# A change to a kernel

A Trainium2 kernel in raw Bass. Each change is traced through the code before it is run; then its result is given, and at the end why.

## The inputs

From the reference program:

~~~python
kernel_name = 'mk_flamingo_gated_d2_seqx_r4_8895c2'
~~~

The reference program's inputs, by name, type and shape:

~~~text
x: float32 [16, 128, 512]
ctx_2048: float32 [16, 128, 512]
g_xattn: float32 [2]
g_ffn: float32 [2]
L0_xattn_Wh: float32 [4, 128, 128]
L0_xattn_wg_w: float32 [512, 512]
L0_xattn_wo_w: float32 [512, 512]
L0_xattn_gn_gamma: float32 [512]
L0_xattn_gn_beta: float32 [512]
L0_ffn_gate_w: float32 [512, 8]
L0_ffn_w1: float32 [8, 512, 256]
L0_ffn_b1: float32 [8, 256]
L0_ffn_w2: float32 [8, 256, 512]
L0_ffn_b2: float32 [8, 512]
L0_ffn_shared_w1: float32 [512, 512]
L0_ffn_shared_b1: float32 [512]
L0_ffn_shared_w2: float32 [512, 512]
L0_ffn_shared_b2: float32 [512]
L1_xattn_ln_w: float32 [512]
L1_xattn_ln_b: float32 [512]
L1_xattn_wq: float32 [2048, 512]
L1_xattn_wq_scale: float32 []
L1_xattn_q_in_scale: float32 [512]
L1_xattn_wqx: float32 [2048, 512]
L1_xattn_wqx_scale: float32 []
L1_xattn_qx_in_scale: float32 [512]
L1_xattn_wk: float32 [1024, 512]
L1_xattn_wk_scale: float32 []
L1_xattn_k_in_scale: float32 [512]
L1_xattn_wv: float32 [1024, 512]
L1_xattn_wv_scale: float32 []
L1_xattn_v_in_scale: float32 [512]
L1_xattn_w_kv_x: float32 [2048, 512]
L1_xattn_qln_w: float32 [128]
L1_xattn_qln_b: float32 [128]
L1_xattn_kln_w: float32 [128]
L1_xattn_kln_b: float32 [128]
L1_xattn_qxln_w: float32 [128]
L1_xattn_qxln_b: float32 [128]
L1_xattn_kxln_w: float32 [128]
L1_xattn_kxln_b: float32 [128]
L1_xattn_wproj: float32 [512, 4096]
L1_xattn_proj_w_scale: float32 []
L1_xattn_proj_in_scale: float32 []
L1_xattn_proj_smooth: float32 [4096]
L1_ffn_W_up: float32 [512, 512]
L1_ffn_W_down: float32 [512, 512]
L1_ffn_W_gate: float32 [8, 512]
L1_ffn_W_expert: float32 [512, 512]
~~~

## The kernel

This version passes the check below. Parts that the changes do not touch are left out, as marked.

~~~python
import numpy as np
import concourse.bass as bass
from concourse import mybir
from contextlib import ExitStack, contextmanager
FP32 = mybir.dt.float32
F32R = mybir.dt.float32r
BF16 = mybir.dt.bfloat16
F16 = mybir.dt.float16
I16 = mybir.dt.int16
U32 = mybir.dt.uint32
ALU = mybir.AluOpType
ACT = mybir.ActivationFunctionType
AX = mybir.AxisListType
P = 128
B = 16
D = 512
KT = D // P
C = 4
# ... lines 19 to 69 left out
class ReadyWeights:
# ... lines 71 to 79 left out
    def where(self, n):
        return divmod(self.first + n, KT)
    def load(self, sp, n):
        quarter, k = self.where(n)
# ... lines 84 to 89 left out
        quarter, k = self.where(n)
        for part, (ready, tile, stored) in enumerate(((self.hi_in, self.hi, self.hi_st),
                                                      (self.lo_in, self.lo[n % len(self.lo)], self.lo_st[n % 2]))):
# ... lines 93 to 113 left out
    def hi_part(self, act, n):
# ... lines 115 to 120 left out
        for _, a, b, f in self.SEGS:
            self.nc.scalar.activation(self.hi[:, a:b], rows[:, a:b], ACT.Copy,
                                      scale=self.env.wfac[:, f * KT + k:f * KT + k + 1])
        self.nc.scalar.activation(self.hi[:, self.PLAIN:], rows[:, self.PLAIN:], ACT.Copy).then_inc(self.hi_in, 1)
# ... lines 125 to 138 left out
class LateWeights(ReadyWeights):
    def at(self, i, delay):
        if not isinstance(i, int):
            return None
        n, rest = divmod(i - LATE_FIRST - delay, LATE_EVERY)
# ... lines 144 to 149 left out
        quarter, k = self.where(n)
# ... lines 151 to 154 left out
        quarter, k = self.where(n)
# ... lines 156 to 176 left out
    def hi_segs(self, act, n, segs):
# ... lines 178 to 182 left out
        for _, a, b, f in segs:
            self.nc.scalar.activation(self.hi[:, a:b], rows[:, a:b], ACT.Copy,
                                      scale=self.env.wfac[:, f * KT + k:f * KT + k + 1])
    def hi_plain(self, act, n):
        self.nc.scalar.activation(self.hi[:, self.PLAIN:], self.rows[n % 2][:, self.PLAIN:], ACT.Copy
# ... lines 188 to 199 left out
class Retention:
# ... lines 201 to 205 left out
        def at(name, kb, shape, dt=FP32):
# ... lines 207 to 312 left out
    def scalar(self, act):
# ... lines 314 to 319 left out
        def high(c):
            for k in range(KT):
                act.wait_ge(self.turned, c * KT + k + 1)
                nc.scalar.activation(self.hi[c % 2][:, k, :], bank[k][:], ACT.Copy).then_inc(self.hi_in, 1)
# ... lines 324 to 327 left out
        nc.scalar.activation(self.m[0][:], bank[7][:].rearrange("p (h n) -> p h n", h=KT), ACT.Copy
                             ).then_inc(self.m_split, 1)
        act.wait_ge(self.wg_in, 16)
        nc.scalar.activation(self.wg[0][:], self.wg_raw, ACT.Copy).then_inc(self.wg_hi, 1)
        high(0)
        roots_of(1)
        for c in range(C):
            for h in range(KT):
# ... lines 336 to 338 left out
                nc.scalar.activation(self.pT[:, h, :], bank[h][:], ACT.Copy).then_inc(self.p_sb, 1)
# ... lines 340 to 347 left out
            if c == 1:
                act.wait_ge(self.wo_in, 16)
                nc.scalar.activation(self.wo[0][:], self.wo_raw[:], ACT.Copy).then_inc(self.wo_hi, 1)
# ... lines 351 to 436 left out
class Values:
# ... lines 438 to 441 left out
        def at(name, kb, shape, dt=FP32):
# ... lines 443 to 540 left out
    def scalar(self, act):
        nc, env = self.nc, self.env
        bank = env.bank
        def scored(c):
            for h in range(KT):
# ... lines 546 to 548 left out
                nc.scalar.activation(self.uT[:, h, :], bank[h][:], ACT.Copy).then_inc(self.u_sb, 1)
        def headed(c):
            for j in range(J):
# ... lines 552 to 554 left out
                nc.scalar.activation(self.o_sb[:, j, :], bank[4 + j][:], ACT.Copy).then_inc(self.o_in, 1)
            act.wait_ge(self.eps_in, c + 1)
            nc.scalar.activation(self.sd[:], self.va[:], ACT.Sqrt).then_inc(self.root, 1)
        def turned(c):
# ... lines 559 to 564 left out
            for f in range(KT):
# ... lines 566 to 568 left out
                nc.scalar.activation(self.z_hi[c % 2][:, f, :], self.z[:, f, :], ACT.Copy).then_inc(self.hi_in, 1)
# ... lines 570 to 666 left out
class Route:
# ... lines 668 to 673 left out
    def place(self, nc, ctx, mem):
        self.gT = mem.at("r_gT", 164, [P, CW], F32R)
        self.b2 = mem.at("r_b2", 166, [P, D], F32R)
        self.tok_in, self.word_in, self.b1_in, self.b2_in, self.gT_in = (
            ctx.enter_context(nc.semaphore("r_" + n)) for n in ("tok_in", "word_in", "b1_in", "b2_in", "gT_in"))
# ... lines 679 to 684 left out
class Sorting:
    N = SLOTS_N
    def __init__(self, nc, env, ctx, mem, xT, route, units):
        self.nc, self.env, self.xT, self.route, self.units = nc, env, xT, route, units
        at = [78.0]
# ... lines 690 to 721 left out
        (self.wg_in, self.wg_hi, self.wg_lo, self.normed, self.turned, self.hi_in, self.lo_in,
         self.lps, self.lsb, self.tps, self.lg_in, self.dif_in, self.e1_in, self.made, self.pad_in, self.scan_in, self.sort_ps,
         self.at_in, self.b2_raw_in, self.b2_hi_in, self.g_in, self.gtp, self.steps, self.gate_steps,
         self.ve_in, self.rs_in) = (
             ctx.enter_context(nc.semaphore("r_" + n)) for n in (
# ... lines 727 to 755 left out
    def gate_high(self, act):
        act.wait_ge(self.wg_in, 16)
        self.nc.scalar.activation(self.wg[:], self.wg_raw[:], ACT.Copy).then_inc(self.wg_hi, 1)
# ... lines 759 to 777 left out
    def high(self, act, c):
        for k in range(KT):
            act.wait_ge(self.turned, c * KT + k + 1)
            self.nc.scalar.activation(self.xT[0][:, ck(c, k)], self.env.bank[k][:], ACT.Copy).then_inc(self.hi_in, 1)
# ... lines 782 to 857 left out
    def scalar(self, act):
        nc, env = self.nc, self.env
        def logits_out(c):
            act.wait_ge(self.lps, c + 1)
            nc.scalar.activation(self.lgT[:, c * CW:(c + 1) * CW], env.bank[4 + c % 2][:], ACT.Copy).then_inc(self.lsb, 1)
# ... lines 863 to 870 left out
        nc.scalar.activation(self.b2_hi[:], self.b2_raw[:], ACT.Copy).then_inc(self.b2_hi_in, 1)
    def gates_out(self, act):
        nc, env = self.nc, self.env
        act.wait_ge(self.gtp, 1)
        nc.scalar.activation(self.route.gT[:], env.bank[7][:], ACT.Copy).then_inc(self.route.gT_in, 1)
# ... lines 876 to 1027 left out
    def at(self, name, kb, shape, dt=FP32):
        return self.nc.alloc_sbuf_tensor_at(name, shape, dt, offset=self.base + int(kb * KB))
class UnitWeights:
    def __init__(self, nc, env, ctx, mem):
        self.nc, self.env = nc, env
        self.experts = mem.at("e_w", 88, [P, E * UW])
        self.raw = [mem.at(f"z_raw{i}", 72 + 8 * i, [P, UW]) for i in range(2)]
        self.hi = [mem.at(f"z_w_hi{i}", 64 + 32 * i, [P, UW], F32R) for i in range(2)]
        self.lo = [mem.at(f"z_w_lo{i}", 72 + 32 * i, [P, UW], F32R) for i in range(2)]
        self.experts_in, self.raw_in0, self.raw_in1, self.hi_in, self.lo_in = (
            ctx.enter_context(nc.semaphore("u_" + n)) for n in ("experts_in", "raw_in0", "raw_in1", "hi_in", "lo_in"))
    def load_expert(self, sp, u):
        sp.dma_start(self.experts[:, u * UW:(u + 1) * UW], self.env.dram["w_units"][u]).then_inc(self.experts_in, 16)
    def load_shared(self, sp, ready, u):
        sp.wait_ge(ready.lo_st[u], 16 * (ready.count // 2))
        sp.dma_start(self.raw[u][:], self.env.dram["w_units"][E + u]).then_inc((self.raw_in0, self.raw_in1)[u], 16)
    def hi_part(self, act, u):
        act.wait_ge((self.raw_in0, self.raw_in1)[u], 16)
        self.nc.scalar.activation(self.hi[u][:], self.raw[u][:], ACT.Copy).then_inc(self.hi_in, 1)
    def lo_part(self, dve, u):
        dve.wait_ge(self.hi_in, u + 1)
        self.nc.vector.tensor_tensor(self.lo[u][:], self.raw[u][:], self.hi[u][:].bitcast(FP32), ALU.subtract
# ... lines 1050 to 1055 left out
class Routed:
# ... lines 1057 to 1088 left out
    def base(self, s):
        group, digit = divmod(s, self.DIGITS)
# ... lines 1091 to 1139 left out
    def scalar(self, act):
        nc, env = self.nc, self.env
        def xT_out(s):
# ... lines 1143 to 1145 left out
            nc.scalar.activation(self.xT[s % 2][:].rearrange("p k n -> p (k n)"), env.bank[s % 2][:], ACT.Copy
# ... lines 1147 to 1157 left out
        def y_out(s):
# ... lines 1159 to 1161 left out
            nc.scalar.activation(self.y[s % 2][:], env.bank[6 + s % 2][:], ACT.Copy).then_inc(self.y_in, 1)
# ... lines 1163 to 1212 left out
class SharedAndQuantised:
    FS = 2 * HT
    def __init__(self, nc, env, ctx, mem, xT, units, hidden, ready, routed, n2, route):
        self.nc, self.env, self.xT, self.units, self.hid, self.ready, self.ro, self.route = (
            nc, env, xT, units, hidden, ready, routed, route)
        self.back = [mem.at(f"z_back{i}", 80 + 2 * i, [P, D]) for i in range(2 * J)]
        self.back_in = [ctx.enter_context(nc.semaphore(f"z_back_in{i}")) for i in range(2 * J)]
        self.comb = ctx.enter_context(nc.semaphore("z_comb"))
        self.xn = mem.at("z_xn", 136, [P, J, D])
        self.x3T = mem.at("z_x3T", 136, [P, KT, CW])
        self.y = [mem.at(f"z_y{i}", 144 + 4 * i, [P, 4 * CW], BF16) for i in range(2)]
        self.xs = [mem.at(f"z_xs{i}", 152 + 4 * i, [P, J, 4, P], F16) for i in range(2)]
        self.n2 = n2
        (self.h_ps, self.h_in, self.lo_in, self.y_ps, self.x_in, self.stats, self.chain, self.n2_in, self.normed,
         self.turned, self.copied, self.y_in, self.clamped, self.whole, self.q_in, stored0, stored1) = (
             ctx.enter_context(nc.semaphore("z_" + n)) for n in (
                 "h_ps", "h_in", "lo_in", "y_ps", "x_in", "stats", "chain", "n2_in", "normed", "turned", "copied",
                 "y_in", "clamped", "whole", "q_in", "stored0", "stored1"))
        self.stored = (stored0, stored1)
        pairs = tuple(zip(units.hi, units.lo))
        self.w1 = [[w[:, 0:KT * HU].rearrange("p (k n) -> p k n", k=KT) for w in pair] for pair in pairs]
        self.w2 = [[w[:, KT * HU:].rearrange("p (k n) -> p k n", k=HT) for w in pair] for pair in pairs]
    def hidden(self, pe, c, fs):
        nc, env = self.nc, self.env
        for f in fs:
            u, i = divmod(f, HT)
            if c == 0 and i == 0:
                pe.wait_ge(self.units.lo_in, u + 1)
            if c * self.FS + f >= 2:
                pe.wait_ge(self.h_in, c * self.FS + f - 1)
            else:
                pe.wait_ge(self.ro.xT_in, SLOTS_N)
            for k in range(KT):
                last = three_products(nc, env.bank[f % 2][:], self.w1[u][0][:, k, ramp(i)], self.w1[u][1][:, k, ramp(i)],
                                      self.xT[0][:, ck(c, k)], self.xT[1][:, ck_lo(c, k)], k == 0, k == KT - 1)
            last.then_inc(self.h_ps, 1)
    def outputs(self, pe, c):
        nc, env = self.nc, self.env
        for j in range(J):
            n = c * J + j
            if n >= 2:
                pe.wait_ge(self.x_in, n - 1)
            else:
                pe.wait_ge(self.ro.h_in, SLOTS_N)
            if c == 0 and j == 0:
                pe.wait_ge(self.route.b2_in, 1)
                pe.wait_ge(self.route.gT_in, 1)
            nc.tensor.matmul(env.bank[2 + j % 2][:], self.route.gT[32 * c:32 * c + 32, ramp(j)],
                             self.route.b2[32 * c:32 * c + 32, :], start=True, stop=False)
            for f in range(self.FS):
                u, i = divmod(f, HT)
                if j == 0:
                    pe.wait_ge(self.lo_in, c * self.FS + f + 1)
                last = three_products(nc, env.bank[2 + j % 2][:], self.hid.h_hi[u][:, i, ramp(j)],
                                      self.hid.h_lo[u][:, i, ramp(j)], self.w2[u][0][:, i, :], self.w2[u][1][:, i, :],
                                      False, f == self.FS - 1)
            last.then_inc(self.y_ps, 1)
    def turn(self, pe, c):
        nc, env = self.nc, self.env
        pe.wait_ge(self.normed, c * J + J)
        for k in range(KT):
            if c:
                pe.wait_ge(self.y_in, (c * KT - KT + k + 1) * 4)
            else:
                pe.wait_ge(self.ro.y_in, SLOTS_N)
            for j in range(J):
                last = nc.tensor.transpose(env.bank[4 + k][:, ramp(j)], self.xn[:, j, ramp(k)], env.ident[:])
            last.then_inc(self.turned, 1)
    def tensor(self, pe):
        self.hidden(pe, 0, range(self.FS))
        self.outputs(pe, 0)
        for c in range(1, C):
            self.hidden(pe, c, range(self.FS))
            self.turn(pe, c - 1)
            self.outputs(pe, c)
    def gelu(self, act, c, f):
        nc, env = self.nc, self.env
        u, i = divmod(f, HT)
        act.wait_ge(self.h_ps, c * self.FS + f + 1)
        if c:
            act.wait_ge(self.y_ps, c * J)
# ... lines 1294 to 1300 stand in the diff
            act.wait_ge(self.turned, n + 1)
            source = env.bank[4 + k][:]
        else:
            act.wait_ge(self.copied, k + 1)
# ... lines 1305 to 1311 stand in the diff
    def scalar(self, act):
        for c in range(C):
            for f in range(self.FS):
                self.gelu(act, c, f)
            if 0 < c < C - 1:
                for k in range(KT):
                    self.scaled(act, c - 1, k)
    def combined(self, c, j):
        return (c * J + j) * 2 + 2
    def gather_back(self, pool, c):
        nc = self.nc
        if c == 0:
            pool.wait_ge(self.units.lo_in, 2)
            pool.wait_ge(self.ro.y_st[0], 16 * ((SLOTS_N + 1) // 2))
            pool.wait_ge(self.ro.y_st[1], 16 * (SLOTS_N // 2))
        for j in range(J):
            if c:
                pool.wait_ge(self.comb, self.combined(c - 1, j))
            for k in range(2):
                nc.gpsimd.indirect_dma_start(
                    self.back[2 * j + k][:], None, self.env.dram["y_rows"],
                    bass.IndirectOffsetOnAxis(ap=self.route.pos[:, k, c * J + j:c * J + j + 1], axis=0)
                ).then_inc(self.back_in[2 * j + k], 16)
    def second_norm(self, pool, c):
        nc, env = self.nc, self.env
        a, half = self.n2[0][:], self.n2[3][:]
        var = env.mv[:, c * J:(c + 1) * J, 1]
        pool.wait_ge(self.stats, (c + 1) * 2 * J)
        nc.gpsimd.tensor_scalar(a, var, 1.0 + LN_EPS, LN_EPS * LN_EPS, ALU.mult, ALU.add).then_inc(self.chain, 1)
        pool.wait_ge(self.chain, c + 2)
        nc.gpsimd.tensor_tensor(env.rstd[:, c * J:(c + 1) * J], a, half, ALU.pow).then_inc(self.n2_in, 1)
    def gpsimd(self, pool):
        self.nc.gpsimd.memset(self.n2[3][:], -0.5).then_inc(self.chain, 1)
        self.gather_back(pool, 0)
        for c in range(C):
            if c + 1 < C:
                self.gather_back(pool, c + 1)
                self.second_norm(pool, c)
    def low(self, dve, c, f):
        nc = self.nc
        u, i = divmod(f, HT)
        dve.wait_ge(self.h_in, c * self.FS + f + 1)
        nc.vector.tensor_tensor(self.hid.h_lo[u][:, i, :], self.hid.h[u][:, i, :],
                                self.hid.h_hi[u][:, i, :].bitcast(FP32), ALU.subtract).then_inc(self.lo_in, 1)
    def added(self, dve, c, j):
        nc, env = self.nc, self.env
        t = c * J + j
        dve.wait_ge(self.y_ps, t + 1)
        dve.wait_ge(self.comb, self.combined(c, j))
        nc.vector.scalar_tensor_tensor(env.x_res[:, t, :], env.bank[2 + j % 2][:], env.gate_tanh[:, 2:3],
                                       env.x_res[:, t, :], ALU.mult, ALU.add).then_inc(self.x_in, 1)
    def combine(self, dve, c, j):
        nc, env = self.nc, self.env
        t = c * J + j
        for k in range(2):
            dve.wait_ge(self.back_in[2 * j + k], 16 * (c + 1))
            if k:
                dve.wait_ge(self.comb, self.combined(c, j) - 1)
            nc.vector.scalar_tensor_tensor(env.x_res[:, t, :], self.back[2 * j + k][:],
                                           self.route.gates[:, k, t:t + 1], env.x_res[:, t, :], ALU.mult, ALU.add
                                           ).then_inc(self.comb, 1)
    def statistics(self, dve, c, j):
        nc, env = self.nc, self.env
        t = c * J + j
        dve.wait_ge(self.x_in, t + 1)
        nc.vector.bn_stats(env.st[:, t, :], env.x_res[:, t, :]).then_inc(self.stats, 1)
        dve.wait_ge(self.stats, 2 * t + 1)
        nc.vector.bn_aggr(env.mv[:, t, :], env.st[:, t, :]).then_inc(self.stats, 1)
    def normalise(self, dve, c):
        nc, env = self.nc, self.env
        dve.wait_ge(self.n2_in, c + 1)
        if c:
            dve.wait_ge(self.turned, c * KT)
        for j in range(J):
            t = c * J + j
            nc.vector.tensor_scalar(self.xn[:, j, :], env.x_res[:, t, :], env.mv[:, t, 0:1], env.rstd[:, t:t + 1],
                                    ALU.subtract, ALU.mult).then_inc(self.normed, 1)
    def rounded(self, dve, c, k):
        nc = self.nc
        n = c * KT + k
# ... lines 1392 to 1429 left out
    def store(self, sp, n):
        c, k = divmod(n, KT)
# ... lines 1432 to 1434 left out
class Dense:
    STEPS = 7 + J
    def __init__(self, nc, env, ctx, mem, home, late, wp_in, a_ps, e_in, x_in, mhalf):
        self.nc, self.env, self.late = nc, env, late
        self.wp_in, self.a_ps, self.e_in, self.rows_in, self.mhalf = wp_in, a_ps, e_in, x_in, mhalf
        def at(name, kb, shape, dt=FP32):
            return mem.at("d_" + name, kb, shape, dt)
        kv, kvx, wq, wqx, spare = (SLOTS[h] for h in home)
        self.raw, self.w = {}, {}
        for name, hi, lo, n in (("gate1", 149, 147, P), ("up", spare, spare + 8, D), ("down", 139, 131, D),
                                ("expert", kv, kv + 8, D)):
            self.raw[name] = at("raw_" + name, lo, [P, KT, n])
# ... lines 1447 to 1466 left out
    def load(self, sp, name):
        sp.dma_start(self.raw[name][:], self.env.dram[name]).then_inc(self.w_in, 16)
    def early_loads(self, sp):
        sp.wait_ge(self.wp_in, 2 * Q)
# ... lines 1471 to 1482 left out
    def high(self, act, name, a, b):
        act.wait_ge(self.w_in, (4 if name == "expert" else 3) * 16)
        last = self.nc.scalar.activation(self.w[name][0][:, a:b, :], self.raw[name][:, a:b, :], ACT.Copy)
        if b == KT:
            last.then_inc(self.whi, 1)
    def low(self, dve, name, a, b):
# ... lines 1489 to 1491 left out
        if name == "gate1":
            self.nc.vector.tensor_tensor(hi[:, :, LOW:LOW + E], self.raw[name][:, :, 0:E], hi[:, :, 0:E].bitcast(FP32),
                                         ALU.subtract).then_inc(self.wlo, 1)
            return
        last = self.nc.vector.tensor_tensor(lo[:, a:b, :], self.raw[name][:, a:b, :], hi[:, a:b, :].bitcast(FP32),
# ... lines 1497 to 1535 left out
    def x_hi(self, act, c, ks):
        for k in ks:
            act.wait_ge(self.turned, c * KT + k + 1)
            self.nc.scalar.activation(self.hi[c][:, k, :], self.bank[2 + k % 2][:], ACT.Copy).then_inc(self.hi_in, 1)
# ... lines 1540 to 1578 left out
    def logits_out(self, act, c):
# ... lines 1580 to 1582 left out
        self.nc.scalar.activation(self.lgT[c % 2][:], self.bank[2][:], ACT.Copy).then_inc(self.gate_out, 1)
# ... lines 1584 to 1722 left out
        for c in (2, 3):
            for f in range(KT):
                self.relu(act, c, f)
    def vector(self, dve):
        self.normalise(dve, 3, range(J))
        self.best(dve, 0)
        self.weight(dve, 0)
        self.add_expert(dve, 0, 0)
        self.add_expert(dve, 0, 1)
        self.x_lo(dve, 3, range(2))
        self.add_shared(dve, 0, 0)
        self.x_lo(dve, 3, range(2, KT))
        self.add_expert(dve, 0, 2)
        self.add_shared(dve, 0, 1)
        self.best(dve, 1)
        self.add_expert(dve, 0, 3)
        self.weight(dve, 1)
        self.add_shared(dve, 0, 2)
        self.best(dve, 2)
        self.add_shared(dve, 0, 3)
        self.weight(dve, 2)
        for c in range(1, C):
            for f in range(KT):
                self.h_low(dve, c, f)
            self.add_expert(dve, c, 0)
            self.add_expert(dve, c, 1)
            if c == 1:
                self.best(dve, 3)
            self.add_shared(dve, c, 0)
            if c == 1:
                self.weight(dve, 3)
            self.add_expert(dve, c, 2)
            self.add_shared(dve, c, 1)
            self.add_expert(dve, c, 3)
            self.add_shared(dve, c, 2)
            self.add_shared(dve, c, 3)
def attention(nc, env, ctx, mem, ready, late, sh):
    n_ = "t_"
    def sb(name, kb, shape, dt=FP32):
        return mem.at(n_ + name, kb, shape, dt)
    NH = 2 * QH + 2 * QG
    KH = 2 * QH
    slots = [sb(f"slot{i}", kb, [P, 2, KT, D], F32R) for i, kb in enumerate(SLOTS)]
    slots32 = [sb(f"raw{i}", kb, [P, 2, 4, D]) for i, kb in enumerate(SLOTS)]
    hn = sb("hn", 64, [P, NH, P])
    hT = sb("hT", 70, [P, NH, P])
    sc = sb("sc", 76, [P, KH, P])
    xh = [sb("xh0", 168, [P, KT, 4, P], F16), sb("xh1", 96, [P, KT, 4, P], F16)]
    x_q = sb("x_q", 100, [P, 2, KT, P], F32R)
    cr = sb("cr", 104, [P, KT, P])
    sqk = sb("sqk", 106, [P, 2 * QG, P])
    pT = sb("pT", 108, [P, KH, P])
    vv = [sb(f"vv{i}", 112 + 2 * i, [P, 2 * QG, P]) for i in range(2)]
    y = sb("y", 116, [P, 2, QH * P], BF16)
    cq = [sb(f"cq{i}", 118 + 2 * i, [P, KH, P], F16) for i in range(2)]
    wp = sb("wp", 122, [P, 8, D], F16)
    x_kv = sb("x_kv", 160, [P, 2, KT, P], F32R)
    c_hi = sb("c_hi", 164, [P, KT, P], F32R)
    c_lo = sb("c_lo", 166, [P, KT, P], F32R)
    cr0 = sb("cr0", 112, [P, KT, P])
    c0_hi = sb("c0_hi", 114, [P, KT, P], F32R)
    c0_lo = sb("c0_lo", 116, [P, KT, P], F32R)
    ss, ve, mhalf, rs = (sb(n, 130 + i / 16, [P, NH]) for i, n in enumerate(("ss", "ve", "mhalf", "rs")))
    mx, sm, ri = (sb(n, 130.25 + i / 32, [P, KH]) for i, n in enumerate(("mx", "sm", "ri")))
    (cr_in, xh_in0, xh_in1, xq_in, xkv_in, chi_in, clo_in, a_ps, b_ps, sqa_in, vcp_in, sqb_in,
     red, ve_in, rs_in, n_in, t_ps, e_in, s_ps, mx_in, ex_in, sum_in, pn_in, pt_ps, pt_in, pv_ps, y_in,
     rnd, cq_in, pj_ps, x_in, half_in, wp_in, wraw_in, kv_w, kvx_w, q_w, qx_w) = (
         ctx.enter_context(cleared_semaphores(nc, [n_ + n for n in (
             "cr_in", "xh_in0", "xh_in1", "xq_in", "xkv_in", "chi_in", "clo_in", "a_ps",
             "b_ps", "sqa_in", "vcp_in", "sqb_in", "red", "ve_in", "rs_in", "n_in", "t_ps", "e_in", "s_ps",
             "mx_in", "ex_in", "sum_in", "pn_in", "pt_ps", "pt_in", "pv_ps", "y_in", "rnd", "cq_in",
             "pj_ps", "x_in", "half_in", "wp_in", "wraw_in", "kv_w", "kvx_w", "q_w", "qx_w")])))
    xh_in = (xh_in0, xh_in1)
    bank = env.bank
    b3 = [bank[i][:].rearrange("p (h n) -> p h n", n=P) for i in range(8)]
    M = Q * B
    FIRST, LOOPS = 3, 4
    KV, KVX, WQ_, WQX, SPARE = range(5)
    homes = [[1, 0, 4, 2, 3]]
    for _ in range(Q):
# ... lines 1803 to 1808 stand in the diff
    def steps(eng, step, end=M - 1):
        for i in range(B + FIRST):
            step(i, i % 2, None)
        for quarter in range(1, Q):
            first = quarter * B + FIRST
            loops = LOOPS if quarter > 1 else 0
            if loops:
                with eng.Fori(0, loops) as v:
                    step(v * 2 + first, FIRST % 2, quarter)
                    step(v * 2 + (first + 1), (FIRST + 1) % 2, quarter)
            for i in range(first + 2 * loops, min(first + B, end)):
                step(i, i % 2, None)
    def number(i):
        return i if isinstance(i, int) else -1
    def has(m):
        return not isinstance(m, int) or 0 <= m < M
    def later(m, first):
        return not isinstance(m, int) or m >= first
    def quarter_of(m, quarter):
        return m // B if quarter is None else quarter
    def opens(m):
        return isinstance(m, int) and m % B == 0
    def sync(sp):
        def context(m):
            if m == 0:
                sp.wait_ge(sh.lo_in, C * sh.FS)
            elif m == 1:
                sp.wait_ge(sh.y_ps, C * J)
            if m:
                sp.wait_ge(clo_in, m)
            sp.dma_start((cr if m else cr0)[:], env.dram["ctxT"][m % B]).then_inc(cr_in, 16)
        def x_rows(m):
            if m < B:
                sp.wait_ge(sh.stored[0], 8 * KT * (m // J + 1))
                sp.wait_ge(sh.stored[1], 8 * KT * (m // J + 1))
            if m == 1:
                sp.wait_ge(sh.y_ps, C * J)
            if m >= 2:
                sp.wait_ge(xkv_in, m - 1)
                sp.wait_ge(xq_in, m - 1)
            sp.dma_start(xh[m % 2][:].rearrange("p k v s -> p (k v s)"),
                         env.dram["xq_scratch"][m % B].rearrange("p k n -> p (k n)")).then_inc(xh_in[m % 2], 16)
        def weights(quarter, seg, loaded):
            sp.dma_start(slots[homes[quarter][seg]][:].bitcast(FP32), ready.dram[quarter, (2, 3, 0, 1)[seg]]
                         ).then_inc(loaded, 16)
        def wproj_rows(quarter):
            sp.dma_start(slots32[homes[quarter][SPARE]][:].rearrange("p i a n -> p (i a) n"),
                         env.dram["w_proj"][quarter]).then_inc(wraw_in, 16)
        ready.all_stored(sp)
        sp.wait_ge(sh.h_ps, 2 * sh.FS)
        for k in range(KT):
            sh.store(sp, k)
        x_rows(0)
        weights(0, KV, kv_w)
        weights(0, WQ_, q_w)
        for k in range(KT):
            sh.store(sp, KT + k)
        sp.wait_ge(sh.h_ps, C * sh.FS)
        weights(0, WQX, qx_w)
        context(0)
        sp.wait_ge(sh.comb, 4 * C * 2)
        weights(0, KVX, kvx_w)
        context(1)
        x_rows(1)
        for k in range(KT - 1):
            sh.store(sp, 2 * KT + k)
        for i in range(M - 2):
            quarter, at = divmod(i, B)
            context(i + 2)
            x_rows(i + 2)
            if i == 0:
                wproj_rows(0)
                sh.store(sp, 3 * KT - 1)
            if i - 1 in LAST_ROWS:
                sh.store(sp, (C - 1) * KT + LAST_ROWS.index(i - 1))
            if i == LATE_FIRST - 1:
                sp.wait_ge(sh.q_in, C * KT)
                late.load(sp, 0)
                late.load(sp, 1)
            if late.at(i, 2) is not None:
# ... lines 1889 to 1895 left out
            if quarter + 1 < Q:
                if at == 6:
                    if quarter >= 1:
                        late.stored(sp, (quarter - 1) * KT + KT)
                    sp.wait_ge(wp_in, quarter * 2 + 2)
# ... lines 1901 to 1912 left out
    def gpsimd(pool):
# ... lines 1914 to 1929 left out
        def step(i, par, quarter):
            if has(i):
                rstd(i, 1)
            if number(i) == M - 4:
                de.rstd(pool, 0)
            if number(i) == M - 2:
# ... lines 1936 to 1944 left out
        pool.wait_ge(sh.y_ps, C * J)
        nc.gpsimd.memset(mhalf[:], -0.5).then_inc(half_in, 1)
        pool.wait_ge(half_in, 1)
        sh.second_norm(pool, C - 1)
# ... lines 1949 to 1953 left out
    def tensor(pe):
# ... lines 1955 to 1962 left out
        def keys_values(m, quarter):
# ... lines 1964 to 1969 left out
            else:
                pe.wait_ge(sh.x_in, C * J)
# ... lines 1972 to 1997 left out
        def turn(m):
            if later(m, 1):
                pe.wait_ge(ex_in, m * 2 - 1)
            else:
                pe.wait_ge(sh.copied, KT)
# ... lines 2003 to 2021 left out
                if later(m, 1):
                    pe.wait_ge(y_in, m * 8 - 4 + 4 * part)
                for h in range(QH):
                    last = nc.tensor.transpose(b3[6 + part][:, h, :], sc[:, (1 - part) * QH + h, :], env.ident[:])
                last.then_inc(pt_ps, 1)
        def attend(m, par):
            for part in range(2):
                pe.wait_ge(pt_in, m * 2 + part + 1)
                for g in range(QG):
                    h = (1 - part) * QH + 2 * g
                    last = nc.tensor.matmul(bank[6 + part][:, g * 256:(g + 1) * 256],
                                            vv[par][:, (1 - part) * QG + g, :], pT[:, h:h + 2, :],
                                            start=True, stop=True)
                last.then_inc(pv_ps, 1)
        def output(m, par, read, quarter):
            if opens(m):
                pe.wait_ge(wp_in, m // B * 2 + 2)
            pe.wait_ge(cq_in, m * 2 + 2)
            pe.wait_ge(ex_in, read)
            if later(m, 1):
                pe.wait_ge(x_in, m)
            for h in range(KH):
                last = nc.tensor.matmul(bank[5][:], cq[par][:, h, :], wp[:, h, :], start=h == 0, stop=h == KH - 1)
            last.then_inc(pj_ps, 1)
        def step(i, par, quarter):
            if has(i + 1):
                keys_values(i + 1, quarter)
                context_keys_values(i + 1, quarter)
            if has(i - 1):
                turn_probs(i - 1)
            if has(i - 3):
                output(i - 3, 1 - par, min(i, M) * 2 if isinstance(i, int) else i * 2, quarter)
            if has(i):
                turn(i)
            if has(i - 1):
                attend(i - 1, 1 - par)
            if has(i):
                scores(i)
            if has(i + 1):
                queries(i + 1, quarter)
        def last_steps():
            pe.wait_ge(n_in, M * 4 - 2)
            de.turn(pe, 0, range(2))
            turn_probs(M - 2)
            output(M - 4, M % 2, M * 2 - 2, None)
            de.turn(pe, 0, range(2, KT))
            attend(M - 2, M % 2)
            turn(M - 1)
            de.turn(pe, 1, range(2))
            scores(M - 1)
            de.turn(pe, 1, range(2, KT))
            de.up(pe, 0, 0)
            de.up(pe, 0, 1)
            turn_probs(M - 1)
            output(M - 3, 1 - M % 2, M * 2, None)
            attend(M - 1, 1 - M % 2)
            de.up(pe, 0, 2)
            output(M - 2, M % 2, M * 2, None)
            de.up(pe, 0, 3)
            de.turn(pe, 2, range(2))
            output(M - 1, 1 - M % 2, M * 2, None)
            de.turn(pe, 2, range(2, KT))
        keys_values(0, None)
        context_keys_values(0, None)
        queries(0, None)
        sh.turn(pe, C - 1)
        steps(pe, step)
        last_steps()
        de.tensor(pe)
    def scalar(act):
        def rows_kv(m, par):
            act.wait_ge(xh_in[par], (m - par) * 8 + 16)
            if later(m, 1):
                act.wait_ge(a_ps, m * 2 - 1)
            env.carry(act)
            nc.scalar.activation(x_kv[:], xh[par][:, :, 2:4, :].rearrange("p k v s -> p v k s"), ACT.Copy
                                 ).then_inc(xkv_in, 1)
        def rows_q(m, par):
            if later(m, 1):
                act.wait_ge(b_ps, m * 2)
# ... lines 2102 to 2114 stand in the diff
            for part in range(2):
                if part and late.at(m - 1, 1) is not None:
                    n = late.at(m - 1, 1)
                    if n == 0:
                        act.wait_ge(sh.stored[0], 8 * C * KT)
                    late.hi_segs(act, n, late.SEGS[0:2])
                if part and number(m) == M - 4:
# ... lines 2122 to 2127 stand in the diff
        def values(m, par):
            if later(m, 2):
                act.wait_ge(pv_ps, m * 2 - 2)
            for part in range(2):
                nc.scalar.activation(vv[par][:, part * QG:part * QG + QG, :], b3[2 + part][:, 2:4, :], ACT.Copy
                                     ).then_inc(vcp_in, 1)
        def squares_b(m):
            for part in range(2):
                act.wait_ge(b_ps, m * 2 + part + 1)
                nc.scalar.activation(hn[:, part * QH:part * QH + QH, :], b3[part][:], ACT.Square).then_inc(sqb_in, 1)
        def exps(m):
            if later(m, 1):
                act.wait_ge(pt_ps, m * 2)
            for part in range(2):
                act.wait_ge(mx_in, m * 2 + part + 1)
                for n in range(QH):
                    h = (1 - part) * QH + n
                    last = nc.scalar.activation(sc[:, h, :], b3[4 + part][:, n, :], ACT.Exp, bias=mx[:, h:h + 1],
                                                accum_out=sm[:, h:h + 1])
                last.then_inc(ex_in, 1)
        def probs_out(m):
            for part in range(2):
                act.wait_ge(pt_ps, m * 2 + part + 1)
                nc.scalar.activation(pT[:, side(part), :], b3[6 + part][:], ACT.Copy).then_inc(pt_in, 1)
        def heads_out(m):
            if late.at(m, 1) is not None:
                late.hi_segs(act, late.at(m, 1), late.SEGS[2:4])
                late.hi_plain(act, late.at(m, 1))
            if number(m) == M - 5:
                de.high(act, "up", 2, KT)
            if number(m) == M - 4:
                de.high(act, "down", 2, KT)
            if number(m) == M - 3:
                de.high(act, "gate1", 0, KT)
            act.wait_ge(t_ps, m * 3 + 1)
            nc.scalar.activation(hT[:, KH:KH + QG, :], b3[4][:, 0:2, :], ACT.Identity, scale=env.col("head_wb", 2),
                                 bias=env.col("head_wb", 3))
            nc.scalar.activation(hT[:, KH + QG:NH, :], b3[4][:, 2:4, :], ACT.Identity, scale=env.col("head_wb", 6),
                                 bias=env.col("head_wb", 7)).then_inc(e_in, 1)
            for part in range(2):
                act.wait_ge(t_ps, m * 3 + 2 + part)
                nc.scalar.activation(hT[:, part * QH:part * QH + QH, :], b3[part][:], ACT.Identity,
                                     scale=env.q_wb[:, 2 * part:2 * part + 1],
                                     bias=env.q_wb[:, 2 * part + 1:2 * part + 2]).then_inc(e_in, 1)
        def scaled_out(m, quarter):
            if later(m, 1):
                act.wait_ge(cq_in, m * 2)
            for part in range(2):
                act.wait_ge(pv_ps, m * 2 + part + 1)
                for h in range(QH):
                    n = quarter_of(m, quarter) * 8 + (1 - part) * QH + h
                    nc.scalar.activation(y[:, part, ramp(h)], b3[6 + part][:, h, :], ACT.Copy,
                                         scale=env.smooth8[:, n:n + 1]).then_inc(y_in, 1)
        def step(i, par, quarter):
            if has(i - 1):
                exps(i - 1)
            if has(i):
                squares_b(i)
            if has(i + 1):
                rows_q(i + 1, 1 - par)
                squares_a(i + 1)
            if has(i - 1):
# ... lines 2190 to 2205 stand in the diff
            de.x_hi(act, 0, range(2))
            probs_out(M - 2)
            de.x_hi(act, 0, range(2, KT))
            heads_out(M - 1)
            de.x_hi(act, 1, range(2))
            scaled_out(M - 2, None)
            exps(M - 1)
            de.relu(act, 0, 0)
            de.x_hi(act, 1, range(2, KT))
            de.relu(act, 0, 1)
            probs_out(M - 1)
            scaled_out(M - 1, None)
            de.relu(act, 0, 2)
            de.high(act, "expert", 0, KT)
            de.relu(act, 0, 3)
        rows_kv(0, 0)
        sh.scaled(act, C - 2, 0)
        sh.scaled(act, C - 2, 1)
        sh.scaled(act, C - 2, 2)
        act.wait_ge(sh.y_ps, C * J)
        rows_q(0, 0)
        sh.scaled(act, C - 2, 3)
        squares_a(0)
        values(0, 0)
        rows_kv(1, 1)
        steps(act, step)
        last_steps()
        de.scalar(act)
    def vector(dve):
        def sums_a(m):
            dve.wait_ge(sqa_in, m * 2 + 2)
            nc.vector.tensor_reduce(ss[:, KH:NH], sqk[:], op=ALU.add, axis=AX.X).then_inc(red, 1)
        def sums_b(m):
            dve.wait_ge(sqb_in, m * 2 + 2)
            nc.vector.tensor_reduce(ss[:, 0:KH], hn[:, 0:KH, :], op=ALU.add, axis=AX.X).then_inc(red, 1)
        def normalise(bk, lo, hi):
            nc.vector.tensor_tensor(hn[:, lo:hi, :], b3[bk][:, 0:hi - lo, :],
                                    rs[:, lo:hi].unsqueeze(2).broadcast_to([P, hi - lo, P]),
                                    ALU.mult).then_inc(n_in, 1)
        def normalise_a(m):
            dve.wait_ge(rs_in, m * 2 + 1)
            dve.wait_ge(vcp_in, m * 2 + 2)
            if later(m, 1):
                dve.wait_ge(t_ps, m * 3 - 2)
            normalise(2, KH, KH + QG)
            normalise(3, KH + QG, NH)
        def normalise_b(m):
            dve.wait_ge(rs_in, m * 2 + 2)
            normalise(0, 0, QH)
            normalise(1, QH, KH)
        def maxima(m):
            for part in range(2):
                dve.wait_ge(s_ps, m * 2 + part + 1)
                nc.vector.tensor_reduce(mx[:, side(part)], b3[4 + part][:], op=ALU.max, axis=AX.X, negate=True
                                        ).then_inc(mx_in, 1)
        def probabilities(m):
            for part in range(2):
                s = side(part)
                dve.wait_ge(ex_in, m * 2 + part + 1)
                nc.vector.reciprocal(ri[:, s], sm[:, s]).then_inc(sum_in, 1)
                dve.wait_ge(sum_in, m * 2 + part + 1)
                nc.vector.tensor_tensor(sc[:, s, :], sc[:, s, :], ri[:, s].unsqueeze(2).broadcast_to([P, QH, P]),
                                        ALU.mult).then_inc(pn_in, 1)
        def rounded(m, par, part):
            dve.wait_ge(y_in, m * 8 + 4 * part + 4)
            if later(m, 2):
                dve.wait_ge(pj_ps, m - 1)
            round_fp8(nc, dve, rnd, m * 4 + 2 * part, y[:, part, :],
                      cq[par][:, side(part), :].rearrange("p h n -> p (h n)")).then_inc(cq_in, 1)
        def residual(m, quarter):
            dve.wait_ge(pj_ps, m + 1)
            row = env.x_res[:, m % B if quarter is None else bass.ds(m - quarter * B, 1), :]
            product = bank[5][:] if quarter is None else bank[5][:].unsqueeze(1)
            nc.vector.scalar_tensor_tensor(row, product, env.coef[:, 1:2], row, ALU.mult, ALU.add).then_inc(x_in, 1)
        def step(i, par, quarter):
            opened, split = late.at(i, 0), late.at(i, 2)
            if has(i - 1):
                maxima(i - 1)
                if opened is not None:
                    late.sums(dve, opened)
                if split is not None:
                    late.lo_segs(dve, split, late.SEGS[0:2])
                de.after_maxima(dve, number(i) - M)
# ... lines 2289 to 2293 left out
            if number(i) == M - 3:
                de.normalise(dve, 0, range(2))
            if number(i) == M - 2:
# ... lines 2297 to 2306 left out
            if not later(i, 1):
                sh.rounded(dve, C - 2, KT - 1)
# ... lines 2309 to 2316 left out
            de.after_residual(dve, number(i) - M)
            if has(i + 1):
                normalise_a(i + 1)
            if number(i) - 1 in LAST_ROWS:
                sh.rounded(dve, C - 1, LAST_ROWS.index(i - 1))
# ... lines 2322 to 2356 left out
        sh.normalise(dve, C - 1)
# ... lines 2358 to 2360 left out
        sh.copy_last(dve)
# ... lines 2362 to 2365 left out
def sorted_to_attention(nc, env, xT, units, mem, hs, n2, route, so):
    with ExitStack() as ctx:
        ready = ReadyWeights(nc, env, [ctx.enter_context(nc.semaphore("w_" + n)) for n in ReadyWeights.NAMES],
# ... lines 2369 to 2377 left out
        sh = SharedAndQuantised(nc, env, ctx, mem, xT, units, hidden, ready, ro, n2, route)
        at_sync, at_gpsimd, at_tensor, at_scalar, at_vector = attention(nc, env, ctx, mem, ready, late, sh)
# ... lines 2380 to 2386 left out
        def _(pool):
            so.gpsimd(pool)
            ro.gpsimd(pool)
            sh.gpsimd(pool)
            at_gpsimd(pool)
        @block.tensor
        def _(pe):
            so.tensor(pe)
            ro.tensor(pe)
            sh.tensor(pe)
            at_tensor(pe)
        @block.scalar
        def _(act):
            so.scalar(act)
            ro.scalar(act)
            sh.scalar(act)
            at_scalar(act)
        @block.vector
        def _(dve):
# ... lines 2406 to 2408 left out
            sh.vector(dve)
            at_vector(dve)
def build(nc, dram):
    env = Env()
    env.dram = dram
    with ExitStack() as top:
        def sb(ctx, name, shape, dt=FP32):
            return ctx.enter_context(nc.sbuf_tensor(name, shape, dt))
# ... lines 2417 to 2454 left out
def laid_out(i):
# ... lines 2456 to 2488 left out
    wq, wqx, wk, wv, wkv, wp = (i["L1_xattn_" + n] for n in ("wq", "wqx", "wk", "wv", "w_kv_x", "wproj"))
    quarters, proj = [], []
    for q in range(Q):
# ... lines 2492 to 2495 left out
        half = wp.shape[1] // 2
        proj.append(rows(np.concatenate([wp[:, a:b], wp[:, half + a:half + b]], 1).T))
# ... lines 2498 to 2526 left out
~~~

## The check

Each version is built for the chip and then run in the instruction-level simulator with its race detector on. The run must end, and the outputs must be finite and agree with the reference within bounds. A version can fail by a data race, a semaphore race, a deadlock, NaN or inf, wrong values, a read of memory that it has not written, or a refusal by the build. The simulator fills memory that was never written with NaN and refuses most reads of bytes that still belong to an earlier tile.

## Change 1, to the kernel above

~~~diff
--- before.py
+++ after.py
@@ -1294,7 +1294,7 @@
         bias = env.col("b1", 2 * E + f)
         nc.scalar.activation(self.hid.h[u][:, i, :], env.bank[f % 2][:], ACT.Gelu, bias=bias)
         nc.scalar.activation(self.hid.h_hi[u][:, i, :], env.bank[f % 2][:], ACT.Gelu, bias=bias).then_inc(self.h_in, 1)
-    def scaled(self, act, c, k):
+    def scaled(self, act, c, k, vs=range(4)):
         nc, env = self.nc, self.env
         n = c * KT + k
         if c < C - 1:
@@ -1305,7 +1305,7 @@
             source = self.x3T[:, k, :]
         if n >= 2:
             act.wait_ge(self.q_in, n - 1)
-        for v in range(4):
+        for v in vs:
             nc.scalar.activation(self.y[n % 2][:, v * CW:(v + 1) * CW], source, ACT.Identity,
                                  scale=env.qa[:, v * KT + k:v * KT + k + 1],
                                  bias=env.qb[:, v * KT + k:v * KT + k + 1]).then_inc(self.y_in, 1)
@@ -1803,6 +1803,7 @@
         kv, kvx, wq, wqx, spare = homes[-1]
         homes.append([spare, kv, kvx, wq, wqx])
     LAST_ROWS = (1, 3, 4, 5)
+    ROW_PIECES = {1: range(0, 3), 2: range(3, 4), 3: range(4, 6), 4: range(6, 9), 5: range(9, 12), 6: range(12, 16)}
     de = Dense(nc, env, ctx, mem, homes[Q - 1], late, wp_in, a_ps, e_in, x_in, mhalf)
     def side(part):
         return slice((1 - part) * QH, (1 - part) * QH + QH)
@@ -2102,13 +2103,24 @@
             env.carry(act)
             nc.scalar.activation(x_q[:], xh[par][:, :, 0:2, :].rearrange("p k v s -> p v k s"), ACT.Copy
                                  ).then_inc(xq_in, 1)
-        def wproj(quarter):
-            if quarter:
+        def wproj(quarter, part):
+            i, a = divmod(part, 2)
+            if quarter and part == 0:
                 act.wait_ge(pj_ps, quarter * B)
-            act.wait_ge(wraw_in, quarter * 16 + 16)
+            if part == 0:
+                act.wait_ge(wraw_in, quarter * 16 + 16)
             raw = slots32[homes[quarter][SPARE]]
-            for i in range(2):
-                nc.scalar.activation(wp[:, 4 * i:4 * i + 4, :], raw[:, i], ACT.Copy).then_inc(wp_in, 1)
+            last = nc.scalar.activation(wp[:, 4 * i + 2 * a:4 * i + 2 * a + 2, :], raw[:, i, 2 * a:2 * a + 2, :], ACT.Copy)
+            if a:
+                last.then_inc(wp_in, 1)
+        def rows_part(i, part):
+            pieces = ROW_PIECES.get(number(i), ())
+            if part < len(pieces):
+                k, v = divmod(pieces[part], 4)
+                sh.scaled(act, C - 1, k, (v,))
+        def wproj_part(i, at, part):
+            if isinstance(i, int) and i % B == at and i < M:
+                wproj(i // B, part)
         def squares_a(m):
             if later(m, 1):
                 act.wait_ge(red, m * 2 - 1)
@@ -2122,6 +2134,9 @@
                     de.high(act, "up", 0, 2)
                 if part and number(m) == M - 3:
                     de.high(act, "down", 0, 2)
+                if part:
+                    rows_part(m - 1, 0)
+                    wproj_part(m - 1, 3, 3)
                 act.wait_ge(a_ps, m * 2 + part + 1)
                 nc.scalar.activation(sqk[:, part * QG:part * QG + QG, :], b3[2 + part][:, 0:2, :], ACT.Square
                                      ).then_inc(sqa_in, 1)
@@ -2190,16 +2205,18 @@
                 probs_out(i - 1)
             if has(i):
                 heads_out(i)
+            rows_part(i, 1)
+            wproj_part(i, 2, 0)
             if has(i + 1):
                 values(i + 1, 1 - par)
+            rows_part(i, 2)
+            wproj_part(i, 2, 1)
             if has(i + 2):
                 rows_kv(i + 2, par)
+            rows_part(i, 3)
             if has(i - 1):
                 scaled_out(i - 1, quarter)
-            if number(i) in LAST_ROWS:
-                sh.scaled(act, C - 1, LAST_ROWS.index(i))
-            if isinstance(i, int) and i % B == 2 and i < M:
-                wproj(i // B)
+            wproj_part(i, 2, 2)
         def last_steps():
             exps(M - 2)
             squares_b(M - 1)
~~~

### Trace

1. The diff, hunk by hunk.
   - `scaled` takes `vs`, so one call may write fewer than four pieces of `y[n % 2]`. It still increments `y_in` once per piece.
   - `ROW_PIECES` maps steps 1 to 6 to pieces 0..15, where a piece is (k, v) = divmod(piece, 4).
   - `wproj(quarter)` becomes `wproj(quarter, part)` with four parts. Each copies two of the eight `wp` row blocks from `slots32`; `wp_in` is incremented by parts 1 and 3.
   - `rows_part` and `wproj_part` are new and are guarded by `number(i)` and `isinstance(i, int)`.
   - `squares_a(m)` calls `rows_part(m - 1, 0)` and `wproj_part(m - 1, 3, 3)` when `part` is 1.
   - `step` calls the remaining parts between `heads_out`, `values`, `rows_kv` and `scaled_out`, with `wproj_part(i, 2, 2)` after `scaled_out`. The old calls at the end of the step are removed.

2. `ROW_PIECES` coverage. Step 1 gives pieces 0-2, step 2 piece 3, step 3 pieces 4-5, step 4 pieces 6-8, step 5 pieces 9-11, step 6 pieces 12-15. Within a step the order is part 0 (in `squares_a(i + 1)`), then 1, 2, 3. All 16 pieces are issued once and in rising order, so `y_in` still gains 4 per n. Steps 1 to 6 are Python integers, so none is dropped.

3. Are the buffers safe with pieces of two n close together? For n = 14, piece 8 (k=2, v=0) at step 4 waits `q_in` at 13, which is the rounding of n = 12; it then writes `y[0]`. For n = 15, piece 12 at step 6 waits `q_in` at 14, the rounding of n = 13, before writing `y[1]`. The line `act.wait_ge(self.q_in, n - 1)` runs in every piece and closes this. `x3T` is read after `copied`, also waited in every call.

4. Could the later pieces stall the Vector engine? It rounds k=0 in its step 2, after `normalise_a(3)`. Piece 3 is issued in `squares_a(3)` ahead of the second squares that `normalise_a(3)` depends on, so it is already issued. For k=3 the last piece comes after `rows_kv(8)` in step 6. That needs `x_rows(8)`, which the sync queue issues at its i = 6 before `sh.store` of n = 15. `LATE_FIRST` is on a line left out, so the position of the `q_in` wait at `LATE_FIRST - 1` cannot be placed against this. Nothing printed shows a cycle here.

5. `wproj` slices. Part 0: i=0, a=0, `wp[:, 0:2]`. Part 1: `wp[:, 2:4]`. Part 2: `wp[:, 4:6]` from `raw[:, 1, 0:2, :]`. Part 3: `wp[:, 6:8]` from `raw[:, 1, 2:4, :]`. Shapes are [P, 2, D] on both sides, an fp32 source to an F16 SBUF output, legal on the Scalar engine. The four parts together equal the two old copies, provided that all four are issued.

6. Quarter 0. Parts 0, 1, 2 are issued at i = 2 and part 3 in `squares_a(4)` at i = 3, since m - 1 = 3 and 3 % 16 = 3. `wp_in` reaches 1, then 2. The tensor engine's `output(0)` at its step 3 waits for 2. Its `context_keys_values(4)` precedes that wait and feeds the squares, and part 3 sits before the wait for the second `a_ps` count. No cycle appears.

7. Quarter 1. Parts 0-2 fall at i = 18, part 3 at i = 19. `steps` runs i = 0..18 in Python; for quarter 1, `loops` is 0, so 19..34 are Python integers as well. Part 3 is issued, and `wp_in` reaches 4. Part 0's `pj_ps` wait of 16 needs `output(15)`, which the tensor engine issues in its step 18 before `turn(18)`, which `heads_out(18)` already required. That wait is met.

8. Quarter 2. Is part 3 still issued? Parts 0-2 need i = 34, the last Python integer of quarter 1's range, so they run and `wp_in` goes to 5. Part 3 needs m - 1 = 35. For quarter 2, `first` = 2·16 + 3 = 35 and `loops = LOOPS if quarter > 1 else 0` gives 4. So i = 35..42 run inside `with eng.Fori(0, loops) as v:` as `step(v * 2 + first, ...)`, a register expression. In that body `squares_a(i + 1)` calls `wproj_part(m - 1, 3, 3)`, whose guard `isinstance(i, int)` is false. No instruction is emitted. The next Python integers are 43..50, and of these only 50 matches a part (remainder 2); no remainder is 3. Part 3 of quarter 2 is never issued. The old code put the whole copy at i = 34, inside the integer range.

9. What waits for the missing increment? On the tensor engine `opens(m)` also demands an integer, so `output(32)` inside its loop does not wait on `wp_in`; it passes on `ex_in` and would read quarter 1's `wp[:, 6:8]`, giving stale projection weights. On the sync queue, `for i in range(M - 2)` is plain Python. At `at == 6` with `quarter + 1 < Q` it issues `sp.wait_ge(wp_in, quarter * 2 + 2)`. For quarter 2, i = 38, the wait is for 6, while `wp_in` stands at 5.

10. Can a later increment release it? The next is part 1 of quarter 3, at Scalar step 50. Reaching step 50 needs `rows_kv` of contexts past 40, which wait on `xh_in`, filled by `x_rows(i + 2)` on this same sync queue. The queue is stopped at i = 38 with `x_rows(40)` the last one issued. So `rows_kv(41)`, at Scalar step 39, waits for an `xh_in` count that never comes, and step 50 is not reached. The wait and its release depend on each other.

11. Does the value of Q, set on a line left out, matter? `loops` with `quarter > 1` implies at least three quarters. With three, the i = 38 wait is not emitted, but `early_loads` has `sp.wait_ge(self.wp_in, 2 * Q)`, which is 6 against a final 5. With four, step 10 holds. Both stop.

12. Weighing. The stale `wp` blocks would give wrong values, but the run does not get as far as a comparison. The split row pieces look sound in the printed lines. The lost part 3 in the `Fori` range happens on every schedule and leaves the sync queue one count short, so the forecast is a hang.

Verdict before the run: it deadlocks (chance of passing: 3 in 100).

### Result

The version deadlocked.

~~~text
DeadlockException: Deadlock detected!
simulate(): machine quiescent with 5 timeline(s) still parked — deadlock:
  Core 0: ACT waits for SP, SP waits for ACT.
  The program has branches, so an instruction said to be still to come may never run.
  Core 0: ACT is stuck at I-21074 (FusedRegOps, just before kernel.py:2098): t_xh_in1 (Sem201) is 320 and must be >= 336. SP I-2622 (DMACopy, kernel.py:1850) would add 16, but comes 3 instructions after I-2617, where SP is stuck; 11 more instructions would add to it.
  Core 0: SP is stuck at I-2617 (DMACopy, kernel.py:1853): t_wp_in (Sem231) is 5 and must be >= 6. ACT I-16710 (Activation, kernel.py:2113) would add 1, but comes 327 instructions after I-21074, where ACT is stuck.
  Core 0: DVE is stuck at I-19611 (EventSemaphore, just before kernel.py:2259): t_rs_in (Sem213) is 80 and must be >= 81. PL I-3693 (TensorTensor, kernel.py:1930) adds 1 on each pass of its loop, and PL is stuck in that loop at I-3702; 32 more instructions would add to it.
  Core 0: PE is stuck at I-21052 (FusedRegOps, just before kernel.py:1961): t_xkv_in (Sem203) is 41 and must be >= 42. ACT I-16216 (Activation, kernel.py:2098) adds 1 on each pass of its loop, and ACT is stuck in that loop at I-21074; 14 more instructions would add to it.
  Core 0: PL is stuck at I-3702 (RegisterAlu, just before kernel.py:1920): t_cr_in (Sem199) is 656 and must be >= 672. SP I-2619 (DMACopy, kernel.py:1840) would add 16, but comes 1 instruction after I-2617, where SP is stuck; 22 more instructions would add to it.
~~~

## Trying a fix

Step 8 found it: part 3 of quarter 2 vanishes inside `Fori`. SP's `t_wp_in` stays 5, needing 6; ACT, starved of `t_xh_in1` (320 against 336), never reaches step 50. Quarter 3 loses its part likewise. Part 3 belongs with part 2, ahead of the next step's `exps`.

~~~diff
--- before.py
+++ after.py
@@ -2137,5 +2137,4 @@
                 if part:
                     rows_part(m - 1, 0)
-                    wproj_part(m - 1, 3, 3)
                 act.wait_ge(a_ps, m * 2 + part + 1)
                 nc.scalar.activation(sqk[:, part * QG:part * QG + QG, :], b3[2 + part][:, 0:2, :], ACT.Square
@@ -2218,4 +2217,5 @@
                 scaled_out(i - 1, quarter)
             wproj_part(i, 2, 2)
+            wproj_part(i, 2, 3)
         def last_steps():
             exps(M - 2)
~~~

Steps 2, 18, 34 and 50 are Python integers, so each quarter raises `wp_in` by two, as before the change. In the loops `output` waits only on `ex_in`, and the `exps` it counts now follow all four parts again. The row pieces and the early `pj_ps` wait already ran without complaint. The remaining risk is a race or ordering fault after step 38, which the deadlock hid. Chance of passing: 92 in 100.

The patched version passed the check.

The run confirms the cure in the simulator; the patched version was not run on a chip. It gives up the gap before the second squares: part 3 now directly follows part 2. "waits only on `ex_in`" is false: `output` also waits on `cq_in` and, from m = 1, `x_in`. "already ran" fits the early `pj_ps` wait for quarters 1 and 2, not quarter 3's at step 50.

## Why change 1 failed

An `isinstance(i, int)` guard emits work only in steps unrolled by Python; this follows from the code of `steps`. Before the change the whole copy stood at the end of step 34, an integer step, before `exps(34)`. Its `ex_in` count of 70 is what protects `output(32)`, since `opens` is false in the loop. A chip would hang too, because the increment is absent from the program.

The trace in hindsight. Step 8 decided it, by running the integer ranges around `Fori`; steps 9 and 10 hold as well.

Step 9's second fault, stale `wp[:, 6:8]` in `output(32)`, was reached: the Tensor engine waits for `xkv_in` 42, past its step 35. The failing run ended before outputs could be compared. The patched version does not have it, since all four parts precede `exps(34)`.

Step 4 left a doubt that rested on the unprinted `LATE_FIRST`. The patched version keeps those row pieces and does not hang in the simulator. Step 11's three-quarter case was not run: the 11 further increments after I-2622 make 32 odd rows, so M is 64 and Q is 4.

To carry over. When work in a partly rolled loop is moved to another step under an `isinstance(i, int)` guard, list the steps emitted as Python integers for every quarter and recount each semaphore at its next wait. Check also which consumer inside the rolled part relied on the old position, as `output` did on `ex_in`.
